# A change to a kernel

A Trainium2 kernel in raw Bass. Each change is traced through the code before it is run; then its result is given, and at the end why.

## The inputs

From the reference program:

~~~python
kernel_name = 'mk_gnn_preln_d1_gnn_r8_a946c1'
~~~

The reference program's inputs, by name, type and shape:

~~~text
x: float32 [12500, 256]
src: int32 [212500]
dst: int32 [212500]
L0_gnn_g0: float32 [256]
L0_gnn_b0: float32 [256]
L0_gnn_W1a: float32 [256, 256]
L0_gnn_b1a: float32 [256]
L0_gnn_g1: float32 [256]
L0_gnn_bt1: float32 [256]
L0_gnn_W1b: float32 [256, 256]
L0_gnn_b1b: float32 [256]
L0_gnn_W2a: float32 [256, 256]
L0_gnn_b2a: float32 [256]
L0_gnn_g2: float32 [256]
L0_gnn_bt2: float32 [256]
L0_gnn_W2b: float32 [256, 256]
L0_gnn_b2b: float32 [256]
~~~

## The kernel

This version passes the check below. Parts that the changes do not touch are left out, as marked.

~~~python
import math
from contextlib import ExitStack
from itertools import islice
import concourse.bass as bass
from concourse import mybir
P = 128
N = 12500
D = 256
E = 212500
KC = D // P
LN_EPS = 1e-5
BN_EPS = 1e-5
NB = (N + P - 1) // P
NPAD = NB * P
LAST = N - (NB - 1) * P
CH = 7
NCH = NB // CH
LB = NCH // 2
NPAIR = NB // 2
PB = 4
DP = 260
PITCH = NB + 2
NPOS = P * PITCH
STRIDES = (4, 5)
TABLE = (1 + len(STRIDES)) * NPOS + 8
LR = 1932
NR = (E + LR - 1) // LR
TAIL = E - (NR - 1) * LR
SORT = 2048
GIVEN = 16 * P
RAW = GIVEN // P
ROWS_OF = [4, 4, 3, 2, 2, 2, 1, 1, 1]
T = len(ROWS_OF)
NT = T * NR
PAIRED = {0: (2, 3), 1: (2, 3), 2: (1, 2), 4: (0, 1), 5: (0, 1), 3: (1,)}
CODED = list(PAIRED)
HOT_AT = {0: 0, 1: 2, 2: 4, 4: 6, 5: 8, 3: 10}
FIRST_AT = {0: 11, 1: 12, 2: 13, 3: 14, 6: 15, 7: 16, 8: 17}
UNITS = 18
PRODUCTS = [([(0, FIRST_AT[t])] if t in FIRST_AT else []) + [(d, HOT_AT[t] + i) for i, d in enumerate(PAIRED.get(t, ()))]
            for t in range(T)]
LAST_PAIRED = max(CODED) + 1
SINGLE = 7
PAIR = 5
SLOT_OVER = [(2 * P, -2.0 ** (32 * 6 - 127)), (3 * P, -2.0 ** (32 * 3 - 127)), (LAST_PAIRED * P, 2.0 ** (32 * 6 - 127))]
SLOT_UNDER = [(2 * P - 1, -2.0 ** (32 * 3 - 127)), (4 * P - 1, 0.0)]
UP = 512
PAD_SRC = 1000 * P + P - 1
SRC_CAP = 13500
REMOVED = float(2 ** 22)
DROPPED = float(2 ** 126)
WHOLE = 1.5 * 2 ** 23
LN_VAR_AT = (12, 47)
LN_REST_AT = (20, 50)
NODES_PER_ROW = LR * N / E
NODE_TOL = 60
LEAST = [g * NODES_PER_ROW - NODE_TOL for g in range(NR)]
BLOCK_END = [max(g for g in range(NR) if LEAST[g] < P * (b + 1)) for b in range(NB)]
BLOCKS_AFTER = [[b for b in range(NB) if BLOCK_END[b] == g] for g in range(NR)]
BLOCKS_REACHED = [min(NB, int(LEAST[g] + 2 * NODE_TOL) // P + 2) for g in range(NR)]
TWICE = 18
ONLY_PAIRS = range(LAST_PAIRED)
ONLY_SINGLES = range(LAST_PAIRED, T)
STORED_FIRST = 3
COPIES_BESIDE = 5
def tiles_of(layer, g):
    return ONLY_PAIRS if layer and g < TWICE else range(T)
TILES = ([(0, g, t) for g in range(NR) for t in range(T)]
         + [(1, g, t) for g in range(TWICE) for t in ONLY_SINGLES]
         + [(1, g, t) for g in range(NR) for t in tiles_of(1, g)])
NUMBER = {tile: k for k, tile in enumerate(TILES)}
def visit(layer, g):
    return layer * (NR + TWICE) + g
def tiles_up_to(layer, g):
    return NUMBER[layer, g, tiles_of(layer, g)[-1]] + 1
RING = 38
LANDINGS = 24
TILE_AT, TILE_BEFORE = [], []
def place_tiles():
    at, holder = 0, [None] * RING
    for k, (_, _, t) in enumerate(TILES):
        n = ROWS_OF[t]
        if at + n > RING:
            at = 0
        TILE_AT.append(at)
        TILE_BEFORE.append(max([h for h in holder[at:at + n] if h is not None] + [k - LANDINGS] * (k >= LANDINGS), default=None))
        holder[at:at + n] = [k] * n
        at += n
place_tiles()
BN_EARLY = max(b for b in range(NB) if BLOCK_END[b - 1] + 4 <= NR - 4)
LAST_PIECES = [(0, 3), (3, 5), (5, 6), (6, 7)]
AT_ONCE = 4
TAKES = NR * RAW // AT_ONCE
QUARTER = 64
assert TWICE % 2 == 0 and BLOCKS_REACHED[TWICE - 1] <= STORED_FIRST * CH and LAST_PAIRED == min(set(range(T)) - set(CODED))
assert NB % (2 * CH) == 0 and TAIL < LR and NR < P and RAW % AT_ONCE == 0
assert all(max(b for b in TILE_BEFORE[:k + 1] if b is not None) >= k - LANDINGS for k in range(LANDINGS, 2 * NT))
assert BLOCK_END[0] >= 1 and len(BLOCKS_AFTER[NR - 1]) == 2 and max(len(x) for x in BLOCKS_AFTER[:NR - 1]) == 1
assert NB * (QUARTER + 1) <= RING * DP and 4 * SORT <= RING * DP and 2 * CH * D <= RING * DP
F32 = mybir.dt.float32
I32 = mybir.dt.int32
I16 = mybir.dt.int16
ALU = mybir.AluOpType
ACT = mybir.ActivationFunctionType
def build(nc, x, src, dst, g0, b0, W1a, b1a, g1, bt1, W1b, b1b, W2a, b2a, g2, bt2, W2b, b2b, out):
    tables = [nc.dram_tensor(f"node_rows_{i}", (TABLE, DP), F32, kind="Internal").ap() for i in range(2)]
    layers = [(W1a, b1a, g1, bt1, W1b, b1b), (W2a, b2a, g2, bt2, W2b, b2b)]
    ctx = ExitStack()
    with ctx:
        def sb(name, shape, dt=F32):
            return ctx.enter_context(nc.sbuf_tensor(name, shape, dt))
        def pb(name, shape):
            return ctx.enter_context(nc.psum_tensor(name, shape, F32))
        def sem(name):
            return ctx.enter_context(nc.semaphore(name))
        acc = sb("acc", [P, (NB + 1) * DP])
        rows = sb("rows", [P, RING * DP])
# ... lines 118 to 124 left out
        work = sb("work", [P, 3 * SORT])
# ... lines 126 to 130 left out
        hots = [work[:, i * UNITS * P:(i + 1) * UNITS * P] for i in range(2)]
        act_major = work[:, 0:CH * D].rearrange("p (u k f) -> p u k f", k=KC, f=P)
        pre_relu = work[:, CH * D:(CH + 2) * D].rearrange("p (u f) -> p u f", f=D)
        gen_diag = work[:, 0:AT_ONCE * P]
        gen_hot = work[:, AT_ONCE * P:2 * AT_ONCE * P]
        gen_rows = work[:, 2 * AT_ONCE * P:2 * AT_ONCE * P + AT_ONCE * (QUARTER + 1)].rearrange(
            "p (j f) -> p j f", f=QUARTER + 1)
# ... lines 138 to 147 left out
        ident = sb("ident", [P, P])
# ... lines 149 to 170 left out
        is_general = sb("is_general", [1, 1], I32)
# ... lines 172 to 191 left out
        agg_ps = [pb(f"agg_ps{i}", [P, 512]) for i in range(2)]
        tr_ps = [pb(f"tr_ps{i}", [P, 512]) for i in range(2)]
# ... lines 194 to 203 left out
        setup_done = sem("setup_done")
# ... lines 205 to 230 left out
        tile_landed = [sem(f"tile_landed{i}") for i in range(LANDINGS)]
        hot_begun = sem("hot_begun")
        onehot_ready = sem("onehot_ready")
        tiles_done = sem("tiles_done")
        walks_done = sem("walks_done")
        sums_added = sem("sums_added")
# ... lines 237 to 243 left out
        gen_turns = sem("gen_turns")
        transposed = sem("transposed")
        pair_measured = sem("pair_measured")
        sum_transposed = sem("sum_transposed")
        sum_taken = sem("sum_taken")
        z_done = sem("z_done")
        z_kept = sem("z_kept")
# ... lines 251 to 261 left out
        def block_of(b):
            return acc[:, bass.ds(b * DP, D)]
        def half_block(b, k):
            return acc[:, bass.ds(b * DP + k * P, P)]
        def chunk_of(c):
            return acc[:, c * (CH * DP):(c + 1) * (CH * DP)].rearrange("p (k f) -> p k f", f=DP)[:, :, 0:D]
        def dram_chunk(dram, c):
            return dram[c * (CH * P):(c + 1) * (CH * P), :].rearrange("(k p) f -> p k f", p=P)
        def short_chunk(dram, sbuf):
            first = (NCH - 1) * CH * P
            cut = first + (CH - 1) * P
            return ((dram[first:cut, :].rearrange("(k p) f -> p k f", p=P), sbuf[:, 0:CH - 1, :]),
                    (dram[cut:N, :], sbuf[0:LAST, CH - 1, :]))
        def x_slot(i):
            return rows[:, i * CH * D:(i + 1) * CH * D].rearrange("p (k f) -> p k f", f=D)
        def at(table, i):
            return table[0:1, bass.ds(i, 1)]
        def tile_rows(k, first, width):
            at_row = (TILE_AT[k] + first) * DP
            return rows[:, at_row:at_row + width]
        def landed(k):
            return 16 * (k // LANDINGS + 1)
        def last_landed(layer, i):
            return landed(max(k for k in range((layer + 1) * NT) if k % LANDINGS == i))
        def by_tile(of, tiles):
            return of[:, :].rearrange("p (g j) -> p j g", j=tiles)
        def bank_tiles(bank):
            return bank[:, :].rearrange("p (j g) -> p j g", g=P)[:, :, 0:NR]
        def places(table, b0, b1):
            return table[0:NPOS, :].rearrange("(p b) f -> p b f", b=PITCH)[:, b0:b1, :]
        def block_rows(b0, b1, step=1):
            return acc[:, :].rearrange("p (b f) -> p b f", f=DP)[:, b0:b1:step, :]
        def strided_places(table, b0, b1):
            for i, stride in enumerate(STRIDES):
                copy = table[(i + 1) * NPOS:(i + 2) * NPOS, :].rearrange("(r p j) f -> r p j f", r=stride, j=PITCH // stride)
                for r in range(stride):
                    first = b0 + (r - b0) % stride
                    n = len(range(first, b1, stride))
                    if n:
                        yield copy[r, :, first // stride:first // stride + n, :], block_rows(first, b1, stride)
        def spare_places(table):
            for b in range(NB, PITCH):
                yield places(table, b, b + 1), block_rows(NB, NB + 1)
                for i, stride in enumerate(STRIDES):
                    copy = table[(i + 1) * NPOS:(i + 2) * NPOS, :].rearrange("(r p j) f -> r p j f", r=stride, j=PITCH // stride)
                    yield copy[b % stride, :, b // stride:b // stride + 1, :], block_rows(NB, NB + 1)
            yield table[TABLE - 8:TABLE, :], acc[0:8, NB * DP:(NB + 1) * DP]
        EDGE_PIECES = ((0, 64), (64, NR - 1 - 64), (NR - 1, 1))
        EDGE_DMAS = 2 * len(EDGE_PIECES)
        CONST_DMAS = 6 + 8
        SPARE = sum(1 for _ in spare_places(tables[0]))
        COPY_DMAS = [sum(1 for _ in strided_places(tables[0], c * CH, (c + 1) * CH)) for c in range(NCH)]
        FIRST_DMAS = [16 * i * (STORED_FIRST + sum(COPY_DMAS[:STORED_FIRST])) for i in (1, 2)]
        TABLE_DMAS = [16 * (NCH - STORED_FIRST + 2 * SPARE), 16 * (2 * (NCH - STORED_FIRST) - 1 + len(LAST_PIECES) + 2 * SPARE)]
        COPIES_DMAS = [16 * i * sum(COPY_DMAS[STORED_FIRST:]) for i in (1, 2)]
        BN = 4
        POOL_LOADED = 5
        POOL_SETUP = 8
        SETUP_PLACES = 8
        SETUP_LANES = 23
        SRC_LIST = [(agg_ps[0], 0, 0, 4), (agg_ps[1], 0, 4, 8), (tr_ps[0], 0, 8, T)]
        LANE_LIST = [(tr_ps[0], 1, 8, T), (tr_ps[1], 0, 0, 4), (mm_ps[0], 0, 4, 8)]
        CODE_PLACES = [(set_ps, 0), (set_ps, 1), (set_ps, 2), (set_ps, 3), (mm_ps[1], 0), (mm_ps[1], 1)]
        def edge_rows(of, at, step, n, width):
            return bass.AP(of.tensor, of.offset + at, [[step, n], [1, width]])
        block = ctx.enter_context(nc.Block())
        @block.sync
        def _(sp):
# ... lines 330 to 349 left out
            def store_rows(t, c, done, count):
                sp.wait_ge(done, count)
                b0, b1 = c * CH, (c + 1) * CH
                sp.dma_start(places(tables[t], b0, b1), block_rows(b0, b1)
                             ).then_inc(first_stored if c < STORED_FIRST else table_stored, 16)
            def copies_of(t):
                for c in range(NCH):
                    for to, of in strided_places(tables[t], c * CH, (c + 1) * CH):
                        yield to, of, first_stored if c < STORED_FIRST else copies_stored
            def store_last_rows():
                for at_block, end in LAST_PIECES:
                    b0, b1 = (NCH - 1) * CH + at_block, (NCH - 1) * CH + end
                    sp.wait_ge(y_out, b1)
                    sp.dma_start(places(tables[1], b0, b1), block_rows(b0, b1)).then_inc(table_stored, 16)
            def store_last(dram, sbuf, stored, first):
                for at_block, end in LAST_PIECES:
                    sp.wait_ge(y_out, first + (NCH - 1) * CH + end)
                    rows_of = dram[((NCH - 1) * CH + at_block) * P:min(dram.shape[0], ((NCH - 1) * CH + end) * P), :]
                    if rows_of.shape[0] % P:
                        to, of = rows_of, sbuf[0:LAST, at_block, :]
                    else:
                        to, of = rows_of.rearrange("(k p) f -> p k f", p=P), sbuf[:, at_block:end, :]
                    sp.dma_start(to, of).then_inc(stored, 16)
# ... lines 373 to 381 left out
            for i, v in enumerate((g0, b0, b1a, g1, bt1, b2a, g2, bt2)):
                sp.dma_start(vec[:, i, :], v.rearrange("(k p) -> p k", p=P),
                             allow_slow_non_contiguous=True).then_inc(consts_loaded, 16)
            copies = copies_of(1)
            for c in range(NCH - 1):
# ... lines 387 to 393 left out
            def load_again(c):
                sp.dma_start(x_slot(c % 2), dram_chunk(x, c)).then_inc(x_again[c % 2], 16)
# ... lines 396 to 408 left out
        def _(pool):
# ... lines 410 to 418 left out
            pool.memset(ones[:, :], 1.0)
            pool.memset(acc[:, :].rearrange("p (b f) -> p b f", f=DP)[:, :, D:DP], 1.0).then_inc(pool_consts, 1)
            done = 0
            def setup(ins):
                nonlocal done
                ins.then_inc(pool_setup, 1)
                done += 1
# ... lines 426 to 441 left out
            def gather(layer, g, t):
                nonlocal freed
                k = NUMBER[layer, g, t]
                before = TILE_BEFORE[k]
                if before is not None and before + 1 > freed:
                    freed = before + 1
                    pool.wait_ge(tiles_done, freed)
                pool.indirect_dma_start(
                    tile_rows(k, 0, ROWS_OF[t] * DP), None, tables[layer][0:NPOS if layer and g < TWICE and t >= LAST_PAIRED else TABLE, :],
                    bass.IndirectOffsetOnAxis(src_all[:, g * T + t:g * T + t + 1], 0)
                ).then_inc(tile_landed[k % LANDINGS], 16)
            for layer in range(2):
                pool.wait_ge(first_stored, FIRST_DMAS[layer])
                pool.wait_ge(table_stored, TABLE_DMAS[layer])
# ... lines 456 to 463 left out
            for i in range(LANDINGS):
                pool.wait_ge(tile_landed[i], last_landed(1, i))
        @block.tensor
        def _(pe):
            pe.sem_inc(y_done, CH)
            pe.sem_inc(sum_transposed, 2)
            pe.wait_ge(setup_done, SETUP_PLACES)
            for of, banks in ((src_rows, raw_ps[0:4]), (dst_rows, raw_ps[4:8])):
                for j in range(RAW):
                    mm = pe.transpose(banks[j // 4][:, (j % 4) * P:(j % 4 + 1) * P], of[:, j * P:(j + 1) * P], ident[:, :])
            mm.then_inc(raw_transposed, 1)
            pe.wait_ge(raw_taken, 1)
            pe.wait_ge(setup_done, SETUP_LANES)
            pe.matmul(agg_ps[0][:, 0:P], ones[:, :], lanes_diag[:, :], start=True, stop=True)
            pe.matmul(agg_ps[0][0:1, P:2 * P], first_block[:, 0:1], ident[:, :], start=True, stop=True
                      ).then_inc(setup_products, 1)
            for b in range(NB):
                pe.wait_ge(h_ready, b // CH + 1)
                for k, bank in enumerate((set_ps, agg_ps[1])):
                    mm = pe.matmul(bank[:, 0:1], half_block(b, k), ones[:, 0:1], start=(b == 0), stop=(b == NB - 1))
            mm.then_inc(bn_summed, 1)
            for q in range(NPAIR):
                if q >= PB:
                    pe.wait_ge(pair_measured, q - PB + 1)
                for u in range(2):
                    for k in range(KC):
                        at_col = (k * 2 + u) * P
                        mm = pe.transpose(pair_ps[q % PB][:, at_col:at_col + P], half_block(2 * q + u, k), ident[:, :])
                mm.then_inc(transposed, 1)
            pe.wait_ge(checks_ready, 1)
            pe.matmul(lane_ps[:, 3 * P:3 * P + 12], ones[:, :], checks[:, :], start=True, stop=True).then_inc(setup_products, 1)
            pe.wait_ge(words_ready, 1)
            pe.wait_ge(pair_measured, NPAIR)
# ... lines 497 to 501 left out
            for t, (bank, place) in zip(CODED, CODE_PLACES):
                mm = pe.transpose(bank[:, place * P:(place + 1) * P], temps[2][:, t * P:(t + 1) * P], ident[:, :])
            mm.then_inc(lists_transposed, 1)
            def shift_product():
                pe.wait_ge(consts_loaded, 16 * CONST_DMAS)
                pe.wait_ge(bn_step, BN)
                for k in range(KC):
                    mm = pe.matmul(set_ps[0:1, 0:D], bn_shift[:, k:k + 1], w_a[0][:, k, :], start=(k == 0), stop=(k == KC - 1))
                mm.then_inc(setup_products, 1)
            def walk(layer):
                width = D + 1 if layer == 0 else D
                def sum_tile(layer, g, t, bank, hot, start, stop):
                    k = NUMBER[layer, g, t]
                    pe.wait_ge(tile_landed[k % LANDINGS], landed(k))
                    for n, (row, unit) in enumerate(PRODUCTS[t]):
                        mm = pe.matmul(bank[:, 0:width], hot[:, unit * P:(unit + 1) * P], tile_rows(k, row, width),
                                       start=(start and n == 0), stop=(stop and n == len(PRODUCTS[t]) - 1))
                    mm.then_inc(tiles_done, 1)
                def sum_row(g, beside=()):
                    pe.wait_ge(onehot_ready, visit(layer, g) + 1)
                    for t in tiles_of(layer, g):
                        if t in beside:
                            beside[t]()
                        sum_tile(layer, g, t, agg_ps[g % 2], hots[g % 2], t == 0, t == tiles_of(layer, g)[-1])
                def sum_singles(g):
                    pe.wait_ge(onehot_ready, visit(layer, g - TWICE) + 1)
                    for t in ONLY_SINGLES:
                        sum_tile(layer, g, t, agg_ps[g % 2], hots[g % 2], t == LAST_PAIRED, t == T - 1)
                def transpose_sum(b, par):
                    pe.wait_ge(sum_taken, b + (layer * NB + 1))
                    for k in range(KC):
                        mm = pe.transpose(tr_ps[par][:, k * P:(k + 1) * P], half_block(b, k), ident[:, :])
                    if layer == 0:
                        mm = pe.matmul(tr_ps[par][0:1, D:D + P], acc[:, b * DP + D:b * DP + D + 1], ident[:, :],
                                       start=True, stop=True)
                    mm.then_inc(sum_transposed, 1)
                def first_product(b, par):
                    pe.wait_ge(sum_taken, b + (layer * NB + 3))
                    pe.wait_ge(z_kept, b + (layer * NB + 1))
                    if layer == 0:
                        pe.wait_ge(setup_done, SETUP_LANES + 1)
                    for o in range(KC):
                        to, last = mm_ps[par][:, o * P:(o + 1) * P], o == KC - 1
                        for k in range(KC):
                            mm = pe.matmul(to, w_a[layer][:, k, o * P:(o + 1) * P], sum_major[:, par, k, :],
                                           start=(o == 0 and k == 0), stop=(last and k == KC - 1 and layer == 1),
                                           skip_group_check=True)
                        if layer == 0:
                            mm = pe.matmul(to, shift_row[0:1, o * P:(o + 1) * P], degree_row[0:1, par, :], start=False,
                                           stop=last, skip_group_check=True)
                    mm.then_inc(z_done, 1)
                def sum_complete(b):
                    pe.wait_ge(sums_added, 2 * (visit(layer, BLOCK_END[b]) + 1))
                with pe.If(pe.value_load(is_general[0:1, 0:1], min_val=0, max_val=1) == 0):
                    def complete(b):
                        sum_complete(b)
                        transpose_sum(b, b % 2)
                    def first_products(g):
                        for b in BLOCKS_AFTER[g]:
                            first_product(b, b % 2)
                    def completes(g):
                        for b in BLOCKS_AFTER[g]:
                            complete(b)
                    if layer:
                        for g in range(TWICE):
                            sum_singles(g)
                    for g in range(NR):
                        if g < NR - 1:
                            sum_row(g)
                        else:
                            sum_row(g, {1: lambda: completes(NR - 2), 2: lambda: first_products(NR - 3),
                                        4: lambda: first_products(NR - 2)})
                        if layer == 0 and g == 1:
                            shift_product()
                        if 2 <= g < NR - 1:
                            first_products(g - 2)
                        if 1 <= g < NR - 1:
                            completes(g - 1)
                    completes(NR - 1)
                    first_products(NR - 1)
                with pe.If(pe.value_load(is_general[0:1, 0:1], min_val=0, max_val=1) == 1):
# ... lines 583 to 586 left out
                    for q in range(D // QUARTER):
                        wide = QUARTER + (layer == 0 and q == D // QUARTER - 1)
                        first_take = (layer * (D // QUARTER) + q) * TAKES
                        with pe.Fori(0, TAKES) as take:
# ... lines 591 to 593 left out
                            with pe.Fori(0, NB) as i:
                                pe.wait_ge(gen_hot_ready, take * (2 * NB) + i + (first_take * 2 * NB + 1))
                                for j in range(AT_ONCE):
                                    mm = pe.matmul(agg_ps[0][:, j * (QUARTER + 1):j * (QUARTER + 1) + wide],
                                                   gen_hot[:, j * P:(j + 1) * P], acc[:, bass.ds(i * DP + q * QUARTER, wide)],
                                                   start=True, stop=True)
                                mm.then_inc(gen_done, 1)
                            pe.wait_ge(gen_added, take * (2 * NB) + (first_take * 2 * NB + NB))
                            pe.sem_inc(gen_turns, 1)
                            with pe.Fori(0, NB) as i:
                                pe.wait_ge(gen_hot_ready, take * (2 * NB) + i + (first_take * 2 * NB + NB + 1))
                                for j in range(AT_ONCE):
                                    mm = pe.matmul(agg_ps[0][:, 0:wide], gen_hot[:, j * P:(j + 1) * P], gen_rows[:, j, 0:wide],
                                                   start=(j == 0), stop=(j == AT_ONCE - 1))
                                mm.then_inc(gen_done, 1)
                    pe.wait_ge(gen_summed, (layer + 1) * (D // QUARTER))
                    pe.sem_inc(tiles_done, 1)
                    for b in range(NB):
                        transpose_sum(b, b % 2)
                        first_product(b, b % 2)
            def second_product(layer):
                for b in range(NB):
                    m = layer * NB + b
                    pe.wait_ge(act_ready, m + 1)
                    pe.wait_ge(y_biased, m + 1)
                    for k in range(KC):
                        mm = pe.matmul(mm_ps[b % 2][:, 0:D], act_major[:, b % CH, k, :], w_b[layer][:, k, :],
                                       start=(k == 0), stop=(k == KC - 1))
                    mm.then_inc(y_done, 1)
            pe.wait_ge(walk_ready, 1)
            for layer in range(2):
# ... lines 625 to 627 left out
        def _(act):
            act.sem_inc(z_kept, 2)
            act.sem_inc(sum_taken, 2)
            def ln_sums(i, k):
                act.wait_ge(x_loaded[k], i * (32 if k == LB - 1 else 16) + 16)
                act.wait_ge(ln_squared, i * LB + max(k - 1, 0))
                first = (i * LB + k) * CH
                for b in range(first, first + CH):
                    ins = act.activation(unread[b % CH], block_of(b), ACT.Copy, accum_out=ln_sum[:, b:b + 1])
                ins.then_inc(ln_summed, 1)
                act.wait_ge(ln_summed, i * LB + k + 1)
                act.activation(ln_less[:, first:first + CH], ln_sum[:, first:first + CH], ACT.Copy, scale=-1.0 / D
                               ).then_inc(ln_centred, 1)
            def ln_squares(i, k):
                act.wait_ge(ln_centred, i * LB + k + 1)
                act.wait_ge(ln_squared, i * LB + k)
                first = (i * LB + k) * CH
                for b in range(first, first + CH):
                    ins = act.activation(unread[b % CH], block_of(b), ACT.Square, bias=ln_less[:, b:b + 1],
                                         accum_out=ln_square[:, b:b + 1])
                ins.then_inc(ln_squared, 1)
            def ln_root_of(i):
                half = slice(i * LB * CH, (i + 1) * LB * CH)
                act.wait_ge(ln_measured, i + 1)
                act.activation(ln_root[:, half], ln_var[:, half], ACT.Sqrt).then_inc(ln_rooted, 1)
            def normalize(i):
                act.wait_ge(ln_ready, i + 1)
                for k in range(LB):
                    for u in range(CH):
                        b = (i * LB + k) * CH + u
                        ins = act.activation(block_of(b), block_of(b), ACT.Relu,
                                             bias=ln_bias[:, b:b + 1], scale=ln_scale[:, b:b + 1])
                    ins.then_inc(h_ready, 1)
            def ln_stats_of(i, k0, k1):
                for k in range(k0, k1):
                    if k < LB:
                        ln_sums(i, k)
                    if k:
                        ln_squares(i, k - 1)
# ... lines 667 to 672 left out
            def bn_root_of(which):
                act.wait_ge(bn_step, which * BN + 2)
                act.activation(bn_root[:, :], bn_var[:, :], ACT.Sqrt).then_inc(bn_rooted, 1)
# ... lines 676 to 704 left out
            def add_self(layer):
                width = D + 1 if layer == 0 else D
                act.wait_ge(self_ready, 1)
                act.wait_ge(first_stored, FIRST_DMAS[layer])
                for b in range(NB):
                    if b == STORED_FIRST * CH:
                        act.wait_ge(table_stored, TABLE_DMAS[layer])
                        act.wait_ge(copies_stored, COPIES_DMAS[layer])
                    to = acc[:, b * DP:b * DP + width]
                    act.activation(to, to, ACT.Identity, scale=self_scale[:, 0:1]).then_inc(self_added, 1)
            def dense(layer):
                add_self(layer)
                if layer == 0:
                    bn_root_of(0)
                    act.wait_ge(consts_loaded, 16 * CONST_DMAS)
                bn_root_of(layer + 1)
                act.wait_ge(bn_step, (2 + layer) * BN)
                for b in range(NB):
                    act.wait_ge(y_done, layer * NB + b + 1)
                    for k in range(KC):
                        ins = act.activation(act_major[:, b % CH, k, :], half_block(b, k), ACT.Relu,
                                             bias=bn_shift[:, k:k + 1], scale=bn_scale[:, k:k + 1])
                    ins.then_inc(act_ready, 1)
# ... lines 728 to 730 left out
        def _(dve):
            dve.sem_inc(y_biased, 2)
            def inverse_root(stage, r, half, var, root, before, done):
                if stage == 0:
                    dve.reciprocal(r, root).then_inc(newton_step, 1)
                if stage == 1:
                    dve.wait_ge(newton_step, before + 1)
                    dve.scalar_tensor_tensor(half, var, -0.5, r, ALU.mult, ALU.mult).then_inc(newton_step, 1)
                if stage == 2:
                    dve.wait_ge(newton_step, before + 2)
                    dve.tensor_tensor(half, half, r, ALU.mult).then_inc(newton_step, 1)
                if stage == 3:
                    dve.wait_ge(newton_step, before + 3)
                    dve.scalar_tensor_tensor(r, half, 1.5, r, ALU.add, ALU.mult).then_inc(done, 1)
            def ln_half_of(i):
                return slice(i * LB * CH, (i + 1) * LB * CH)
            def ln_variances(i):
                dve.wait_ge(ln_squared, (i + 1) * LB)
                half = ln_half_of(i)
                dve.tensor_scalar(ln_var[:, half], ln_square[:, half], 1.0 / D, LN_EPS, ALU.mult, ALU.add).then_inc(ln_measured, 1)
            def ln_rest(i, stage):
                half = ln_half_of(i)
                if stage == 0:
                    dve.wait_ge(ln_rooted, i + 1)
                if stage < 4:
                    inverse_root(stage, ln_scale[:, half], ln_half[:, half], ln_var[:, half], ln_root[:, half], 3 * i, ln_scaled)
                if stage == 4:
                    dve.wait_ge(ln_scaled, i + 1)
                    dve.tensor_tensor(ln_bias[:, half], ln_less[:, half], ln_scale[:, half], ALU.mult).then_inc(ln_ready, 1)
            def ln_beside(n):
                for i in range(2):
                    if n == LN_VAR_AT[i]:
                        ln_variances(i)
                    if 0 <= n - LN_REST_AT[i] < 5:
                        ln_rest(i, n - LN_REST_AT[i])
            done = 0
            def setup(ins):
                nonlocal done
                ins.then_inc(setup_done, 1)
                done += 1
            first_dst = dst_rows[:, 0:1]
# ... lines 772 to 778 left out
            setup(dve.scalar_tensor_tensor(src_above, src_above, 0.0, node_steps, ALU.is_equal, ALU.mult))
            dve.wait_ge(setup_done, done)
            setup(dve.tensor_scalar(src_int, src_int, 7, None, ALU.logical_shift_right))
            dve.wait_ge(setup_done, done)
            setup(dve.scalar_tensor_tensor(src_rows, third_ints[:, 0:GIVEN], float(PITCH), src_int, ALU.mult, ALU.add))
            assert done == SETUP_PLACES
# ... lines 785 to 789 left out
            setup(dve.scalar_tensor_tensor(checks[:, 2:3], first_dst, 0.0, ident[:, 0:1], ALU.is_gt, ALU.mult))
            dve.wait_ge(setup_done, done)
            setup(dve.scalar_tensor_tensor(other[:, 0:LR], src_above, 0.0, keys[:, 0:LR], ALU.add, ALU.add,
                                           accum_out=checks[:, 0:1]))
# ... lines 794 to 797 left out
            setup(dve.memset(keys[:, LR:SORT], REMOVED))
            dve.wait_ge(setup_done, done)
            setup(dve.tensor_scalar(checks[:, 3:4], node_off[:, 1:2], float(NODE_TOL * NODE_TOL), None, ALU.is_gt))
            setup(dve.scalar_tensor_tensor(third[:, 0:LR], src_rows[:, 0:LR], float(P), third[:, 0:LR], ALU.mult, ALU.add))
# ... lines 802 to 804 left out
            def step(ins):
                nonlocal sorted_to
                ins.then_inc(sort_step, 1)
                sorted_to += 1
            def after():
                dve.wait_ge(sort_step, sorted_to)
            dve.wait_ge(setup_done, done)
            step(dve.tensor_tensor(third[:, 0:LR], third[:, 0:LR], node_steps, ALU.subtract))
            after()
            step(dve.scalar_tensor_tensor(keys[:, 0:LR], src_above, -REMOVED, third[:, 0:LR], ALU.mult, ALU.add))
            def sort_rows(beside=None):
                of, to = keys, other
                half, n = 1, 0
# ... lines 818 to 950 left out
            setup(dve.tensor_scalar(check_sum[:, :], lane_ps[:, 3 * P:3 * P + 12], 0.0, 0.0, ALU.add, ALU.add,
                                    accum_out=faults[:, 0:1]))
            dve.wait_ge(setup_done, done)
            dve.tensor_scalar(is_general[:, :], faults[0:1, :], 0.5, None, ALU.is_gt)
            dve.tensor_scalar(self_scale[:, :], faults[:, :], 0.5, 1.0, ALU.is_lt, ALU.add).then_inc(self_ready, 1)
# ... lines 956 to 962 left out
            def measure(half, b):
                for k in range(KC):
                    ins = dve.bn_stats(bn_stats[:, k, bass.ds(b * 6 + 3, 6)], half(k))
                return ins
            def place_of(b):
                return (b - BN_EARLY) % NB
# ... lines 969 to 994 left out
            def shift_of_h():
                dve.wait_ge(consts_loaded, 16 * CONST_DMAS)
                dve.wait_ge(pair_measured, NPAIR)
                scale_and_shift(0, vec[:, 0, :], vec[:, 1, :])
                dve.wait_ge(setup_products, 3)
                dve.tensor_copy(shift_row[:, :], set_ps[0:1, 0:D]).then_inc(setup_done, 1)
            def place(layer, g):
                hot = hots[g % 2]
# ... lines 1003 to 1015 left out
                for t in (4, 5):
                    both = hot[:, HOT_AT[t] * P:(HOT_AT[t] + 1) * P]
                    ins = dve.scalar_tensor_tensor(both, lane_ps[:, 0:P], lanes[:, t:t + 1], both, ALU.is_equal, ALU.add)
                ins.then_inc(onehot_ready, 1)
            def place_singles(g):
                lanes = lane_all[:, g * T + LAST_PAIRED:(g + 1) * T]
                n = T - LAST_PAIRED
                dve.tensor_tensor(hots[g % 2][:, FIRST_AT[LAST_PAIRED] * P:(FIRST_AT[LAST_PAIRED] + n) * P].rearrange("p (j f) -> p j f", f=P),
                                  lanes.unsqueeze(2).to_broadcast([P, n, P]),
                                  lane_ps[:, 0:P].unsqueeze(1).to_broadcast([P, n, P]),
                                  ALU.is_equal).then_inc(onehot_ready, 1)
            def begin_walk(layer):
                with dve.If(dve.value_load(is_general[0:1, 0:1], min_val=0, max_val=1) == 0):
                    for g in range(2):
                        if layer:
                            place_singles(g)
                        else:
                            place(layer, g)
            def walk(layer):
                width = D + 1 if layer == 0 else D
                def add_sums(g, tiles, visits):
                    col = dve.value_load(at(group_col, g), min_val=0, max_val=(NB - 1) * DP)
                    dve.wait_ge(tiles_done, tiles)
                    dve.wait_ge(sums_added, 2 * visits)
                    dve.wait_ge(self_added, layer * NB + BLOCKS_REACHED[g])
                    for of, lanes in ((col, in_first), (col + DP, in_second)):
                        to = acc[:, bass.ds(of, width)]
                        dve.scalar_tensor_tensor(to, agg_ps[g % 2][:, 0:width], lanes[:, g:g + 1], to,
                                                 ALU.mult, ALU.add).then_inc(sums_added, 1)
                def add_row(g):
                    add_sums(g, tiles_up_to(layer, g), visit(layer, g))
                def take_sum(b):
                    dve.wait_ge(sum_transposed, layer * NB + b + 3)
                    if layer == 0:
                        dve.tensor_copy(degree_row[0:1, b % 2, :], tr_ps[b % 2][0:1, D:D + P])
                        for k in range(KC):
                            ins = dve.tensor_scalar(sum_major[:, b % 2, k, :], tr_ps[b % 2][:, k * P:(k + 1) * P],
                                                    bn_scale[:, k:k + 1], None, ALU.mult)
                    else:
                        ins = dve.tensor_copy(sum_major[:, b % 2, :, :].rearrange("p k f -> p (k f)"), tr_ps[b % 2][:, 0:D])
                    ins.then_inc(sum_taken, 1)
                def keep_z(b):
                    dve.wait_ge(z_done, layer * NB + b + 1)
                    for k in range(KC):
                        ins = dve.tensor_scalar(half_block(b, k), mm_ps[b % 2][:, k * P:(k + 1) * P],
                                                vec[:, 2 + 3 * layer, k:k + 1], None, ALU.add)
                    ins.then_inc(z_kept, 1)
                def measure_kept(b, at_place):
                    dve.wait_ge(z_kept, b + (layer * NB + 3))
                    return measure(lambda k: half_block(b, k), at_place)
                def sum_early():
                    count = float(BN_EARLY * P)
                    dve.wait_ge(bn_early, 4 * layer + 1)
                    dve.memset(bn_stats[:, :, 0:1], count).then_inc(bn_early, 1)
                    for k in range(KC):
                        ins = dve.bn_aggr(bn_stats[:, k, 1:3], bn_stats[:, k, 3 + (NB - BN_EARLY) * 6:3 + NB * 6])
                    ins.then_inc(bn_early, 1)
                    dve.wait_ge(bn_early, 4 * layer + 3)
                    dve.tensor_scalar(bn_stats[:, :, 2], bn_stats[:, :, 2], count, None, ALU.mult).then_inc(bn_early, 1)
                with dve.If(dve.value_load(is_general[0:1, 0:1], min_val=0, max_val=1) == 0):
                    def blocks(what, g):
                        for b in BLOCKS_AFTER[g] if g >= 0 else []:
                            what(b)
                    def measure_early(b):
                        ins = measure_kept(b, place_of(b))
                        if b == BN_EARLY - 1:
                            ins.then_inc(bn_early, 1)
# ... lines 1083 to 1171 left out
            def dense(layer):
                dve.wait_ge(z_measured, layer + 1)
                scale_and_shift(layer + 1, vec[:, 3 + 3 * layer, :], vec[:, 4 + 3 * layer, :])
                for b in range(NB):
                    par, c, u = b % 2, b // CH, b % CH
                    if layer == 1 and u == 0:
                        dve.wait_ge(x_again[c % 2], 16 * (c // 2 + 1 + (c == NCH - 1)))
                    dve.wait_ge(y_done, layer * NB + b + 1 + CH)
                    dve.tensor_tensor(pre_relu[:, par, :], mm_ps[par][:, 0:D], bias_b[layer][:, :], ALU.add
                                      ).then_inc(y_biased, 1)
                    dve.wait_ge(y_biased, layer * NB + b + 3)
                    if layer == 0:
                        dve.tensor_scalar(block_of(b), pre_relu[:, par, :], 0.0, None, ALU.max).then_inc(y_out, 1)
                    else:
                        dve.scalar_tensor_tensor(block_of(b), pre_relu[:, par, :], 0.0, x_slot(c % 2)[:, u, :],
                                                 ALU.max, ALU.add).then_inc(y_out, 1)
# ... lines 1188 to 1195 left out
_INS = ["x", "src", "dst"] + [f"L0_gnn_{n}" for n in
                              ("g0", "b0", "W1a", "b1a", "g1", "bt1", "W1b", "b1b", "W2a", "b2a", "g2", "bt2", "W2b", "b2b")]
def kernel(**inputs):
# ... lines 1199 to 1203 left out
    for name in _INS:
        a = np.ascontiguousarray(inputs[name])
        arrays[f"in_{name}"] = a
        aps.append(nc.dram_tensor(f"in_{name}", a.shape, mybir.dt.from_np(a.dtype), kind="ExternalInput").ap())
    out = nc.dram_tensor("out_0", (N, D), F32, kind="ExternalOutput").ap()
# ... lines 1209 to 1212 left out
~~~

## The check

Each version is built for the chip and then run in the instruction-level simulator with its race detector on. The run must end, and the outputs must be finite and agree with the reference within bounds. A version can fail by a data race, a semaphore race, a deadlock, NaN or inf, wrong values, a read of memory that it has not written, or a refusal by the build. The simulator fills memory that was never written with NaN and refuses most reads of bytes that still belong to an earlier tile.

## Change 1, to the kernel above

~~~diff
--- before.py
+++ after.py
@@ -56,6 +56,9 @@
 NODE_TOL = 60
 LEAST = [g * NODES_PER_ROW - NODE_TOL for g in range(NR)]
 BLOCK_END = [max(g for g in range(NR) if LEAST[g] < P * (b + 1)) for b in range(NB)]
+FIRST_END = 13
+assert all(BLOCK_END[b] <= min(b + FIRST_END, NR - 1) for b in range(NB))
+BLOCK_END = [min(b + FIRST_END, NR - 1) for b in range(NB)]
 BLOCKS_AFTER = [[b for b in range(NB) if BLOCK_END[b] == g] for g in range(NR)]
 BLOCKS_REACHED = [min(NB, int(LEAST[g] + 2 * NODE_TOL) // P + 2) for g in range(NR)]
 TWICE = 18
@@ -73,19 +76,20 @@
     return layer * (NR + TWICE) + g
 def tiles_up_to(layer, g):
     return NUMBER[layer, g, tiles_of(layer, g)[-1]] + 1
-RING = 38
-LANDINGS = 24
+RING = 2 * sum(ROWS_OF)
+LANDINGS = 2 * T
+FIRST_ROW = [sum(ROWS_OF[:t]) for t in range(T)]
 TILE_AT, TILE_BEFORE = [], []
+def landing(g, t):
+    return g % 2 * T + t
 def place_tiles():
-    at, holder = 0, [None] * RING
-    for k, (_, _, t) in enumerate(TILES):
-        n = ROWS_OF[t]
-        if at + n > RING:
-            at = 0
+    holder, lander = [None] * RING, [None] * LANDINGS
+    for k, (_, g, t) in enumerate(TILES):
+        at, n = g % 2 * sum(ROWS_OF) + FIRST_ROW[t], ROWS_OF[t]
         TILE_AT.append(at)
-        TILE_BEFORE.append(max([h for h in holder[at:at + n] if h is not None] + [k - LANDINGS] * (k >= LANDINGS), default=None))
+        TILE_BEFORE.append(max([h for h in holder[at:at + n] + [lander[landing(g, t)]] if h is not None], default=None))
         holder[at:at + n] = [k] * n
-        at += n
+        lander[landing(g, t)] = k
 place_tiles()
 BN_EARLY = max(b for b in range(NB) if BLOCK_END[b - 1] + 4 <= NR - 4)
 LAST_PIECES = [(0, 3), (3, 5), (5, 6), (6, 7)]
@@ -94,7 +98,7 @@
 QUARTER = 64
 assert TWICE % 2 == 0 and BLOCKS_REACHED[TWICE - 1] <= STORED_FIRST * CH and LAST_PAIRED == min(set(range(T)) - set(CODED))
 assert NB % (2 * CH) == 0 and TAIL < LR and NR < P and RAW % AT_ONCE == 0
-assert all(max(b for b in TILE_BEFORE[:k + 1] if b is not None) >= k - LANDINGS for k in range(LANDINGS, 2 * NT))
+assert NR % 2 == 0 and all(b is not None and b < k for k, b in enumerate(TILE_BEFORE) if k >= LANDINGS)
 assert BLOCK_END[0] >= 1 and len(BLOCKS_AFTER[NR - 1]) == 2 and max(len(x) for x in BLOCKS_AFTER[:NR - 1]) == 1
 assert NB * (QUARTER + 1) <= RING * DP and 4 * SORT <= RING * DP and 2 * CH * D <= RING * DP
 F32 = mybir.dt.float32
@@ -131,6 +135,7 @@
         hots = [work[:, i * UNITS * P:(i + 1) * UNITS * P] for i in range(2)]
         act_major = work[:, 0:CH * D].rearrange("p (u k f) -> p u k f", k=KC, f=P)
         pre_relu = work[:, CH * D:(CH + 2) * D].rearrange("p (u f) -> p u f", f=D)
+        staged = [work[:, (2 * UNITS * P) + i * DP:(2 * UNITS * P) + (i + 1) * DP] for i in range(2)]
         gen_diag = work[:, 0:AT_ONCE * P]
         gen_hot = work[:, AT_ONCE * P:2 * AT_ONCE * P]
         gen_rows = work[:, 2 * AT_ONCE * P:2 * AT_ONCE * P + AT_ONCE * (QUARTER + 1)].rearrange(
@@ -244,6 +249,7 @@
         gen_turns = sem("gen_turns")
         transposed = sem("transposed")
         pair_measured = sem("pair_measured")
+        block_staged = sem("block_staged")
         sum_transposed = sem("sum_transposed")
         sum_taken = sem("sum_taken")
         z_done = sem("z_done")
@@ -279,10 +285,10 @@
         def tile_rows(k, first, width):
             at_row = (TILE_AT[k] + first) * DP
             return rows[:, at_row:at_row + width]
-        def landed(k):
-            return 16 * (k // LANDINGS + 1)
+        def landed(layer, g):
+            return 16 * (layer * (NR // 2) + g // 2 + 1)
         def last_landed(layer, i):
-            return landed(max(k for k in range((layer + 1) * NT) if k % LANDINGS == i))
+            return landed(layer, NR - 1)
         def by_tile(of, tiles):
             return of[:, :].rearrange("p (g j) -> p j g", j=tiles)
         def bank_tiles(bank):
@@ -449,7 +455,7 @@
                 pool.indirect_dma_start(
                     tile_rows(k, 0, ROWS_OF[t] * DP), None, tables[layer][0:NPOS if layer and g < TWICE and t >= LAST_PAIRED else TABLE, :],
                     bass.IndirectOffsetOnAxis(src_all[:, g * T + t:g * T + t + 1], 0)
-                ).then_inc(tile_landed[k % LANDINGS], 16)
+                ).then_inc(tile_landed[landing(g, t)], 16)
             for layer in range(2):
                 pool.wait_ge(first_stored, FIRST_DMAS[layer])
                 pool.wait_ge(table_stored, TABLE_DMAS[layer])
@@ -510,36 +516,33 @@
                 mm.then_inc(setup_products, 1)
             def walk(layer):
                 width = D + 1 if layer == 0 else D
-                def sum_tile(layer, g, t, bank, hot, start, stop):
-                    k = NUMBER[layer, g, t]
-                    pe.wait_ge(tile_landed[k % LANDINGS], landed(k))
+                def sum_tile(par, t, bank, hot, arrived, start, stop):
+                    pe.wait_ge(tile_landed[landing(par, t)], arrived)
                     for n, (row, unit) in enumerate(PRODUCTS[t]):
-                        mm = pe.matmul(bank[:, 0:width], hot[:, unit * P:(unit + 1) * P], tile_rows(k, row, width),
+                        at_row = (par * sum(ROWS_OF) + FIRST_ROW[t] + row) * DP
+                        mm = pe.matmul(bank[:, 0:width], hot[:, unit * P:(unit + 1) * P], rows[:, at_row:at_row + width],
                                        start=(start and n == 0), stop=(stop and n == len(PRODUCTS[t]) - 1))
                     mm.then_inc(tiles_done, 1)
-                def sum_row(g, beside=()):
-                    pe.wait_ge(onehot_ready, visit(layer, g) + 1)
-                    for t in tiles_of(layer, g):
+                def sum_row(par, g, arrived, tiles, beside=()):
+                    pe.wait_ge(onehot_ready, g + (visit(layer, 0) + 1))
+                    for t in tiles:
                         if t in beside:
                             beside[t]()
-                        sum_tile(layer, g, t, agg_ps[g % 2], hots[g % 2], t == 0, t == tiles_of(layer, g)[-1])
+                        sum_tile(par, t, agg_ps[par], hots[par], arrived, t == tiles[0], t == tiles[-1])
                 def sum_singles(g):
                     pe.wait_ge(onehot_ready, visit(layer, g - TWICE) + 1)
                     for t in ONLY_SINGLES:
-                        sum_tile(layer, g, t, agg_ps[g % 2], hots[g % 2], t == LAST_PAIRED, t == T - 1)
-                def transpose_sum(b, par):
+                        sum_tile(g % 2, t, agg_ps[g % 2], hots[g % 2], landed(layer, g), t == LAST_PAIRED, t == T - 1)
+                def transpose_sum(b, par, of):
                     pe.wait_ge(sum_taken, b + (layer * NB + 1))
                     for k in range(KC):
-                        mm = pe.transpose(tr_ps[par][:, k * P:(k + 1) * P], half_block(b, k), ident[:, :])
+                        mm = pe.transpose(tr_ps[par][:, k * P:(k + 1) * P], of[:, k * P:(k + 1) * P], ident[:, :])
                     if layer == 0:
-                        mm = pe.matmul(tr_ps[par][0:1, D:D + P], acc[:, b * DP + D:b * DP + D + 1], ident[:, :],
-                                       start=True, stop=True)
+                        mm = pe.matmul(tr_ps[par][0:1, D:D + P], of[:, D:D + 1], ident[:, :], start=True, stop=True)
                     mm.then_inc(sum_transposed, 1)
                 def first_product(b, par):
                     pe.wait_ge(sum_taken, b + (layer * NB + 3))
                     pe.wait_ge(z_kept, b + (layer * NB + 1))
-                    if layer == 0:
-                        pe.wait_ge(setup_done, SETUP_LANES + 1)
                     for o in range(KC):
                         to, last = mm_ps[par][:, o * P:(o + 1) * P], o == KC - 1
                         for k in range(KC):
@@ -550,33 +553,61 @@
                             mm = pe.matmul(to, shift_row[0:1, o * P:(o + 1) * P], degree_row[0:1, par, :], start=False,
                                            stop=last, skip_group_check=True)
                     mm.then_inc(z_done, 1)
-                def sum_complete(b):
-                    pe.wait_ge(sums_added, 2 * (visit(layer, BLOCK_END[b]) + 1))
                 with pe.If(pe.value_load(is_general[0:1, 0:1], min_val=0, max_val=1) == 0):
                     def complete(b):
-                        sum_complete(b)
-                        transpose_sum(b, b % 2)
+                        pe.wait_ge(block_staged, layer * NB + b + 1)
+                        transpose_sum(b, b % 2, staged[b % 2])
                     def first_products(g):
                         for b in BLOCKS_AFTER[g]:
                             first_product(b, b % 2)
                     def completes(g):
                         for b in BLOCKS_AFTER[g]:
                             complete(b)
+                    def one_row(g, beside=()):
+                        sum_row(g % 2, g, landed(layer, g), tiles_of(layer, g), beside)
+                    def one_row_and_blocks(g):
+                        one_row(g)
+                        if layer == 0 and g == 1:
+                            shift_product()
+                            pe.wait_ge(setup_done, SETUP_LANES + 1)
+                        if g >= 2:
+                            first_products(g - 2)
+                        if g >= 1:
+                            completes(g - 1)
+                    def rows_by_twos(g0, g1, with_blocks):
+                        assert g0 % 2 == 0 and g1 % 2 == 0 and g1 > g0
+                        tiles = tiles_of(layer, g0)
+                        assert all(tiles_of(layer, g) == tiles for g in range(g0, g1))
+                        assert all(BLOCKS_AFTER[max(g - 1, 0)] == ([g - 1 - FIRST_END] if with_blocks else [])
+                                   and BLOCKS_AFTER[max(g - 2, 0)] == ([g - 2 - FIRST_END] if with_blocks else [])
+                                   for g in range(g0, g1))
+                        with pe.Fori(0, (g1 - g0) // 2) as i:
+                            for par in range(2):
+                                g = i * 2 + (g0 + par)
+                                sum_row(par, g, i * 16 + landed(layer, g0), tiles)
+                                if with_blocks:
+                                    first_product(i * 2 + (g0 + par - 2 - FIRST_END), (par - 2 - FIRST_END) % 2)
+                                    b, b_par = i * 2 + (g0 + par - 1 - FIRST_END), (par - 1 - FIRST_END) % 2
+                                    pe.wait_ge(block_staged, b + (layer * NB + 1))
+                                    transpose_sum(b, b_par, staged[b_par])
                     if layer:
                         for g in range(TWICE):
                             sum_singles(g)
-                    for g in range(NR):
-                        if g < NR - 1:
-                            sum_row(g)
-                        else:
-                            sum_row(g, {1: lambda: completes(NR - 2), 2: lambda: first_products(NR - 3),
-                                        4: lambda: first_products(NR - 2)})
-                        if layer == 0 and g == 1:
-                            shift_product()
-                        if 2 <= g < NR - 1:
-                            first_products(g - 2)
-                        if 1 <= g < NR - 1:
-                            completes(g - 1)
+                        rows_by_twos(0, FIRST_END - 1, False)
+                        begun = FIRST_END - 1
+                        alone = TWICE
+                    else:
+                        one_row_and_blocks(0)
+                        one_row_and_blocks(1)
+                        rows_by_twos(2, FIRST_END - 1, False)
+                        begun = FIRST_END - 1
+                        alone = FIRST_END + 3
+                    for g in range(begun, alone):
+                        one_row_and_blocks(g)
+                    rows_by_twos(alone, NR - 2, True)
+                    one_row_and_blocks(NR - 2)
+                    one_row(NR - 1, {1: lambda: completes(NR - 2), 2: lambda: first_products(NR - 3),
+                                     4: lambda: first_products(NR - 2)})
                     completes(NR - 1)
                     first_products(NR - 1)
                 with pe.If(pe.value_load(is_general[0:1, 0:1], min_val=0, max_val=1) == 1):
@@ -609,7 +640,7 @@
                     pe.wait_ge(gen_summed, (layer + 1) * (D // QUARTER))
                     pe.sem_inc(tiles_done, 1)
                     for b in range(NB):
-                        transpose_sum(b, b % 2)
+                        transpose_sum(b, b % 2, acc[:, b * DP:(b + 1) * DP])
                         first_product(b, b % 2)
             def second_product(layer):
                 for b in range(NB):
@@ -712,8 +743,16 @@
                         act.wait_ge(copies_stored, COPIES_DMAS[layer])
                     to = acc[:, b * DP:b * DP + width]
                     act.activation(to, to, ACT.Identity, scale=self_scale[:, 0:1]).then_inc(self_added, 1)
+            def stage_blocks(layer):
+                width = D + 1 if layer == 0 else D
+                with act.If(act.value_load(is_general[0:1, 0:1], min_val=0, max_val=1) == 0):
+                    for b in range(NB):
+                        act.wait_ge(sums_added, 2 * (visit(layer, BLOCK_END[b]) + 1))
+                        act.wait_ge(sum_transposed, layer * NB + b + 1)
+                        act.copy(staged[b % 2][:, 0:width], acc[:, b * DP:b * DP + width]).then_inc(block_staged, 1)
             def dense(layer):
                 add_self(layer)
+                stage_blocks(layer)
                 if layer == 0:
                     bn_root_of(0)
                     act.wait_ge(consts_loaded, 16 * CONST_DMAS)
~~~

### Trace

1. The diff in order.
- Constants: `BLOCK_END` becomes `min(b + 13, NR - 1)`, with a check on the old values; `BLOCKS_AFTER` and `BN_EARLY` follow.
- Ring: `RING` goes from 38 to `2 * sum(ROWS_OF)`, `LANDINGS` from 24 to `2 * T`; slots are now fixed by (g % 2, t). Touches `rows`, `tile_landed`, `TILE_BEFORE`.
- A new assert on `TILE_BEFORE`.
- `staged`: two slices of `work`. New semaphore `block_staged`.
- `landed(layer, g)` and `last_landed` are recounted; the gather increments `tile_landed[landing(g, t)]`.
- PE: `sum_tile`, `sum_row` take a parity; `transpose_sum` reads a given source; the `setup_done` wait moves out of `first_product`; `sum_complete` is removed; `complete` waits on `block_staged`; the g loop becomes `Fori` by twos.
- General path: `transpose_sum` reads `acc`.
- ACT: `stage_blocks(layer)` is added in `dense`, between `add_self` and `bn_root_of(0)`.

2. Constants. NB = 98, NR = 110, nodes per row 113.647. The old end is the largest g below (128b + 188) / 113.647: b=0 gives 1, b=89 gives 101, b=90 gives 103 (11705.6 < 11708), b=95 gives 108, b=96 and 97 give 109. Each is at most min(b + 13, 109), with equality at b=90, so the assert holds. New ends: 13, 14, ..., 108 for b=95, then 109 twice. `len(BLOCKS_AFTER[NR - 1]) == 2` and a maximum of 1 elsewhere hold. `BN_EARLY` needs `BLOCK_END[b - 1] <= 102`, hence 90, the same as before (101 for b=89). Closed.

3. Ring. `sum(ROWS_OF)` = 20, `RING` = 40, `LANDINGS` = 18. `rows` grows by 2 * 260 * 4 = 2080 bytes per partition. `acc`, `rows` and `work` together are 102960 + 41600 + 24576 = 169136 bytes; the other tensors are partly left out, so no total is formed. Tile k=18 (0, 2, 0) has `TILE_BEFORE` 0; tile 990 (1, 0, 6) has the layer-0 tile (0, 108, 6) as holder. Every entry past 17 is set and smaller than k, so the assert passes. `pool.wait_ge(tiles_done, freed)` then covers both the slot and the landing semaphore.

4. Landing counts. Each (parity, t) receives 55 gathers per layer. In layer 1 the singles go g = 0..17 first and then from 18 on, so g is still ascending for each t. The value 16 * (55 * layer + g // 2 + 1) is right: g=0 gives 16, layer 1 g=0 gives 896, g=109 gives 1760. Can the next gather on that semaphore fill the count early? Its issue waits for `tiles_done` of the previous holder, so no two are in flight together. That matches the warning of the Trainium skill's DMA page about shared semaphores. Closed.

5. `Fori` arithmetic on PE. Layer 0: rows 0 and 1 alone, `rows_by_twos(2, 12, False)`, rows 12..15, `rows_by_twos(16, 108, True)`, 108, 109. For g=16, `BLOCKS_AFTER[15]` = [2] and `[14]` = [1]; for g=107, [93] and [92]. Both match the assert. In the loop at i=0, par=0: `first_product` takes b = 1 with parity (-15) % 2 = 1, and the transpose takes b = 2 with parity 0. The last trip ends with first product 92 and transpose 93; row 108 does first product 93 and transpose 94; row 109 does 95, then products 94 and 95; the tail does 96 and 97. No block is lost. Layer 1: (0, 12) all `ONLY_PAIRS`, 12..17 single, (18, 108) all `range(T)`. Closed.

6. `staged`. It starts at column 4608, ends at 5128, inside 6144, beyond both `hots` (0..4608), `act_major` (to 1792) and `pre_relu` (to 2304). Writer: ACT's `act.copy(...)`, width 257 in layer 0; readers: `of[:, k * P:(k + 1) * P]` and `of[:, D:D + 1]`. Reuse: before block b, ACT waits `sum_transposed >= layer * NB + b + 1`. With the initial 2, that value is reached when block b-2 is transposed: layer 0 b=2 needs 3, after block 0; layer 1 b=0 needs 99, after block 96. Closed.

7. Does `keep_z` overwrite block b while ACT copies it? The chain `block_staged`, `sum_transposed`, `sum_taken`, `z_done` precedes `keep_z`. The `is_general` read on ACT follows `act.wait_ge(self_ready, 1)`, whose increment sits on the DVE instruction after the `is_general` write; the Trainium skill's PSUM page gives VectorE a strict FIFO queue. Closed.

8. What does ACT now do before it reaches `bn_root_of(0)`? Its order in layer 0 is `add_self(0)`, `stage_blocks(0)`, `bn_root_of(0)`. For block 0, `stage_blocks` waits
`act.wait_ge(sums_added, 2 * (visit(layer, BLOCK_END[b]) + 1))` = 2 * (13 + 1) = 28.
DVE's `add_sums` gives 2 per row, and each waits `tiles_done` for that row. So 28 needs PE to finish rows 0 to 13.

9. What does PE do before row 13? `one_row_and_blocks(1)` runs `sum_row` for g=1 and then `shift_product()`:
`pe.wait_ge(bn_step, BN)` with BN = 4, then it reads `bn_shift`.
Rows 2 and up are issued after it on the same engine, so with PE standing here `sums_added` reaches at most 4.

10. Who brings `bn_step` to 4? `shift_of_h` on DVE calls `scale_and_shift(0, ...)`, whose body is left out. The printed ends are these: `bn_root_of(0)` waits `bn_step >= 2`, computes `bn_root` from `bn_var` by Sqrt and increments `bn_rooted`; the readers of `bn_scale` and `bn_shift` treat a multiple of BN as ready (`act.wait_ge(bn_step, (2 + layer) * BN)`). Scale and shift of a batch norm depend on the inverse root, so steps 3 and 4 lie behind ACT's root. The only printed call with index 0 is in `dense(0)`, now after all of `stage_blocks(0)`.

11. Could an escape exist? Before the change the same ACT call followed only `add_self(0)`, which waits on stores and not on the walk, so PE's wait at g=1 could be met. Now even ACT's last staging, block 97, must pass first: `sums_added >= 220` and `sum_transposed >= 98`. Only the general path skips staging, through `act.If(... == 0)`; drawn inputs that meet the tolerances take the fast path. The cycle is: ACT waits `sums_added` 28; DVE waits `tiles_done` of row 2, or `bn_rooted` and `setup_products` 3; PE waits `bn_step` 4; that waits on ACT's root. No timing avoids it.

12. Remaining place: the moved `setup_done` wait follows `shift_product` at g=1 and precedes every fast-path `first_product` of layer 0. The general path's `setup_done` wait, if any, is in left-out lines.

13. Weighing: the ring, counts, loops and staging reuse hold by the printed lines. The order on ACT, with `stage_blocks(0)` ahead of `bn_root_of(0)`, closes a cycle on every schedule of the fast path, met after row 1 of layer 0. The residual doubt is the left-out `scale_and_shift` body and the unformed space total. The forecast is a hang.

Verdict before the run: it deadlocks (chance of passing: 4 in 100).

### Result

The version deadlocked.

~~~text
DeadlockException: Deadlock detected!
simulate(): machine quiescent with 20 timeline(s) still parked — deadlock:
  Core 0: DVE waits for ACT, ACT waits for DVE.
  The program has branches, so an instruction said to be still to come may never run.
  Core 0: DVE is stuck at I-16124 (Reciprocal, kernel.py:774): bn_rooted (Sem130) is 0 and must be >= 1. ACT I-14443 (Activation, kernel.py:706) would add 1, but comes 197 ins
~~~

## Trying a fix

Steps 8 to 10 found this fault. DVE's Reciprocal, stuck on `bn_rooted` 0 against 1, opens the inverse root; ACT I-14443 is the Sqrt of `bn_root_of(0)`, queued behind `stage_blocks(0)`. The message is cut after "197 ins". That root must precede staging.

~~~diff
--- before.py
+++ after.py
@@ -753,8 +753,8 @@
             def dense(layer):
                 add_self(layer)
-                stage_blocks(layer)
                 if layer == 0:
                     bn_root_of(0)
                     act.wait_ge(consts_loaded, 16 * CONST_DMAS)
+                stage_blocks(layer)
                 bn_root_of(layer + 1)
                 act.wait_ge(bn_step, (2 + layer) * BN)
~~~

The first root again follows only `add_self(0)`, so DVE can finish shift and scale and PE can pass row 1. Staging still precedes `bn_root_of(layer + 1)`, whose statistics need the staged blocks; the constant loads do not depend on the walk. No count or space changes. The remaining risk is a second fault hidden so far, in the rolled loops, the ring, the SBUF total or the left-out DVE order, none of which has run past row 1. Chance of passing: 77 in 100.

The patched version passed the check.

The run confirms that the first root had to precede staging, and that ring, rolled loops and staging pass together; it tested none alone, and the patched version was not run on a chip. The patch cures the fault and gives up no part of the change. It also puts the constants wait ahead of staging, an order not needed; that wait could follow staging. The forecast's open "SBUF total" was already settled, since the failing version had been built and simulated.

## Why change 1 failed

The deciding rule comes from the code, and the message agrees with it: an engine must not wait for output of the walk before it produces what the walk waits for ahead of that output. Before the change, `dense(0)` had only `add_self(0)` ahead of the first root, and its waits are on `self_ready` and on stores, none on the walk. A chip would hang too (not run): the Trainium skill's page on debugging hangs lists unsatisfiable semaphore waits as a cause.

The trace in hindsight. The forecast of a hang was right. Steps 8 to 11 decided it, by comparing ACT's order with what PE and DVE need before row 13. Step 10 rested on the left-out body of `scale_and_shift`; the message supports its inference. Step 11 left out the `self_ready` wait of `add_self(0)`, which does not depend on the walk either. It listed PE as a link and gave DVE alternative waits; the message names only DVE and ACT, a shorter cycle that its `bn_rooted` alternative already allowed. Recounts agree: 28, 220, 98, 169136 bytes, and old end 103 for b=90. The failing run reached the simulator, which settles the space total that step 3 left open. No second fault showed; the patched version keeps the ring, loops and staging.

To carry over. When a new block of work with cross-engine waits is inserted into one engine's stream, list every increment that comes after it on that engine, and check that none of them is needed by the other engines before they can satisfy its waits.
